# A change to a kernel

A Trainium2 kernel in raw Bass. Each change is traced through the code before it is run; then its result is given, and at the end why.

## The inputs

From the reference program:

~~~python
kernel_name = 'mk_dlrm_tower_d1_rec_r8_ae8b43'
~~~

The reference program's inputs, by name, type and shape:

~~~text
dense_ctx: float32 [512, 16]
ids: int32 [512, 39]
tbl_0: float32 [12500, 16]
tbl_1: float32 [12500, 16]
tbl_2: float32 [1000, 16]
tbl_3: float32 [1250, 16]
tbl_4: float32 [1250, 16]
tbl_5: float32 [1000, 16]
tbl_6: float32 [1250, 16]
tbl_7: float32 [125000, 16]
tbl_8: float32 [125000, 16]
tbl_9: float32 [1000, 16]
tbl_10: float32 [125000, 16]
tbl_11: float32 [125000, 16]
tbl_12: float32 [1250, 16]
tbl_13: float32 [125000, 16]
tbl_14: float32 [1250, 16]
tbl_15: float32 [1000, 16]
tbl_16: float32 [1250, 16]
tbl_17: float32 [12500, 16]
tbl_18: float32 [1000, 16]
tbl_19: float32 [12500, 16]
tbl_20: float32 [125000, 16]
tbl_21: float32 [1250, 16]
tbl_22: float32 [1250, 16]
tbl_23: float32 [12500, 16]
tbl_24: float32 [1000, 16]
tbl_25: float32 [1000, 16]
tbl_26: float32 [12500, 16]
tbl_27: float32 [1250, 16]
tbl_28: float32 [12500, 16]
tbl_29: float32 [125000, 16]
tbl_30: float32 [125000, 16]
tbl_31: float32 [12500, 16]
tbl_32: float32 [125000, 16]
tbl_33: float32 [125000, 16]
tbl_34: float32 [1250, 16]
tbl_35: float32 [12500, 16]
tbl_36: float32 [12500, 16]
tbl_37: float32 [1250, 16]
tbl_38: float32 [1000, 16]
W_top1: float32 [400, 512]
b_top1: float32 [512]
W_top2: float32 [512, 256]
b_top2: float32 [256]
W_top3: float32 [256, 1]
L0_rec_W0: float32 [128, 1521]
L0_rec_b0: float32 [128]
L0_rec_W1: float32 [128, 4992]
L0_rec_b1: float32 [128]
L0_rec_W2: float32 [128, 4992]
L0_rec_b2: float32 [128]
~~~

## The kernel

This version passes the check below.

~~~python
from contextlib import ExitStack
import numpy as np
import concourse.bass as bass
from concourse import mybir
F32 = mybir.dt.float32
I32 = mybir.dt.int32
ALU = mybir.AluOpType
ACT = mybir.ActivationFunctionType
AX_X = mybir.AxisListType.X
VOCABS = [12500, 12500, 1000, 1250, 1250, 1000, 1250, 125000, 125000, 1000, 125000, 125000, 1250,
          125000, 1250, 1000, 1250, 12500, 1000, 12500, 125000, 1250, 1250, 12500, 1000, 1000, 12500,
          1250, 12500, 125000, 125000, 12500, 125000, 125000, 1250, 12500, 12500, 1250, 1000]
B, FIELDS, D, H = 512, 39, 16, 128
CTX = 16
N1, N2 = 512, 256
COLS = B * D
CW = 512
CHUNKS = COLS // CW
CB = CW // D
HALF_CHUNKS = CHUNKS // 2
HB = B // 2
BLK_B = 128 // D
BLKS = CW // 128
SHIFTS = FIELDS // 2 + 1
SPT = 128 // FIELDS
PK = SPT * FIELDS
QT = -(-SHIFTS // SPT)
QT_LAST = (SHIFTS - (QT - 1) * SPT) * FIELDS
X_ROWS = SPT * QT - 1 + FIELDS
DUP = X_ROWS - FIELDS
GT = 4
L0_TILES = [GT, QT - GT]
L1_TILES = [GT] * (FIELDS // GT) + [FIELDS % GT]
L0G, L1G = len(L0_TILES), len(L1_TILES)
PER_CHUNK = L0G + L1G
XS, PS = 4, 3
FPG = 128 // CB
GATHERS = -(-FIELDS // FPG)
DUP_G = DUP // FPG
def needed(count):
    return not isinstance(count, int) or count > 0
def first_tile(k):
    return k * GT
def l0_index(m, k):
    return k if isinstance(m, int) and m == 0 else L0G + PER_CHUNK * (m - 1) + k
def l1_index(n, k, last):
    return L0G + PER_CHUNK * n + (0 if last else L0G) + k
def slot_of(kind, k, last, ring):
    index = L0G + k if kind == 0 else L0G + L0G + k
    if kind == 1 and last:
        index = L0G + PER_CHUNK * (CHUNKS - 1) + k
    return index % ring
def l1_loads_before(n, k, last):
    slot = slot_of(1, k, last, XS)
    regular = sum(slot_of(1, i, False, XS) == slot for i in range(L1G))
    own = sum(slot_of(1, i, last, XS) == slot for i in range(k + 1))
    return n * regular + own
assert PER_CHUNK % XS == 0 and PER_CHUNK % PS == 0 and L0G == 2 and CHUNKS % 2 == 0
def build(nc, ids, bases, tables, x_rows, w0a, w0b, w1, w2, biases, ctx_in, wt1, wt1c, bt1, wt2, bt2, wt3,
          ident_in, mask_in, out):
    with ExitStack() as stack:
        def sb(name, shape, dt=F32):
            return stack.enter_context(nc.sbuf_tensor(name, shape, dt))
        def ps(name):
            return stack.enter_context(nc.psum_tensor(name, [128, 512], F32))
        def sem(name):
            return stack.enter_context(nc.semaphore(name))
        ids_sb = sb("ids_sb", [128, CHUNKS, GATHERS], I32)
        bases_sb = sb("bases_sb", [128, GATHERS], I32)
        index = sb("index", [128, CHUNKS, GATHERS], I32)
        rows_now = sb("rows_now", [128, 2, GATHERS], I32)
        passed = sb("passed", [128, 1], I32)
        emb = sb("emb", [128, 2, GATHERS, D])
        w0_sb = sb("w0_sb", [PK, QT, H])
        w0b_sb = sb("w0b_sb", [PK, QT, H])
        w1_sb = sb("w1_sb", [128, FIELDS, H])
        w2_sb = sb("w2_sb", [128, FIELDS, H])
        bias_sb = sb("bias_sb", [128, 3])
        bias2d = sb("bias2d", [128, 1])
        wt1_sb = sb("wt1_sb", [128, 3, N1])
        wt1c_sb = sb("wt1c_sb", [CTX, N1])
        bt1_sb = sb("bt1_sb", [128, N1 // 128])
        wt2_sb = sb("wt2_sb", [128, N1 // 128, N2])
        bt2_sb = sb("bt2_sb", [128, N2 // 128])
        wt3_sb = sb("wt3_sb", [128, N2 // 128])
        ctx_sb = sb("ctx_sb", [CTX, B])
        ident = sb("ident", [128, 128])
        mask = sb("mask", [128, BLK_B])
        factors = sb("factors", [128, XS, GT, CW])
        products = sb("products", [128, PS, GT, CW])
        rows3 = sb("rows3", [PK, CW])
        xrow = sb("xrow", [FIELDS, CW])
        x1 = sb("x1", [128, CW])
        x2 = sb("x2", [128, CW])
        x2t = sb("x2t", [128, BLKS, 128])
        diag = sb("diag", [128, BLKS, FIELDS, BLK_B])
        g_sb = sb("g_sb", [128, FIELDS, HB])
        z = sb("z", [128, 3, B])
        h1 = factors[:, 0, :, :]
        h2 = factors[:, 1, 0:N2 // 128, :]
        y_sb = sb("y_sb", [1, B])
        quad_ps, cubic_ps, xt_ps, x2t_ps = ps("quad_ps"), ps("cubic_ps"), ps("xt_ps"), ps("x2t_ps")
        g_ps = [ps("g_ps0"), ps("g_ps1")]
        z3_ps, y_ps = ps("z3_ps"), ps("y_ps")
        ids_loaded, index_ready = sem("ids_loaded"), sem("index_ready")
        rows_picked = sem("rows_picked")
        gathered, xd_written = sem("gathered"), sem("xd_written")
        w0_loaded, w1_loaded, late_loaded, small_loaded = (
            sem("w0_loaded"), sem("w1_loaded"), sem("late_loaded"), sem("small_loaded"))
        w0_ready, bias_ready = sem("w0_ready"), sem("bias_ready")
        shift_loaded = [sem(f"shift_loaded{i}") for i in range(XS)]
        xb_loaded = [sem(f"xb_loaded{i}") for i in range(XS)]
        rows3_loaded, xrow_loaded = sem("rows3_loaded"), sem("xrow_loaded")
        products_ready, groups_done = sem("products_ready"), sem("groups_done")
        quad_ready, x1_stored = sem("quad_ready"), sem("x1_stored")
        cubic_ready, x2_stored = sem("cubic_ready"), sem("x2_stored")
        xt_ready, diag_built = sem("xt_ready"), sem("diag_built")
        x2t_ready, x2t_stored = sem("x2t_ready"), sem("x2t_stored")
        g_ready, g_stored = sem("g_ready"), sem("g_stored")
        z1_summed, z2_summed = sem("z1_summed"), sem("z2_summed")
        z3_ready, z3_stored = sem("z3_ready"), sem("z3_stored")
        mlp_ready, mlp_stored = sem("mlp_ready"), sem("mlp_stored")
        out_written = sem("out_written")
        block = stack.enter_context(nc.Block())
        @block.gpsimd
        def _(pool):
            pool.wait_ge(ids_loaded, 32)
            for m in range(CHUNKS):
                last = nc.gpsimd.tensor_tensor(index[:, m, :], ids_sb[:, m, :], bases_sb[:, :], ALU.add)
            last.then_inc(index_ready, 1)
            pool.wait_ge(index_ready, 1)
            def gather(m, buf):
                nc.gpsimd.tensor_copy(rows_now[:, buf, :], index[:, m, :] if isinstance(m, int)
                                      else index[:, bass.ds(m, 1), :].rearrange("p a g -> p (a g)")
                                      ).then_inc(rows_picked, 1)
                pool.wait_ge(rows_picked, m + 1)
                nc.gpsimd.tensor_tensor(passed[:, :], index[:, 0, 0:1], index[:, 0, 0:1], ALU.add)
                for g in range(GATHERS):
                    parts = CB * min(FPG, FIELDS - g * FPG)
                    nc.gpsimd.indirect_dma_start(
                        out=emb[0:parts, buf, g, :], out_offset=None, in_=tables[:, :],
                        in_offset=bass.IndirectOffsetOnAxis(ap=rows_now[0:parts, buf, g:g + 1], axis=0),
                    ).then_inc(gathered, 16)
                pool.wait_ge(gathered, 16 * GATHERS * (m + 1))
            gather(0, 0)
            gather(1, 1)
            with pool.Fori(2, CHUNKS) as m:
                pool.wait_ge(xd_written, 16 * 2 * FPG * m)
                gather(m, 1)
        @block.sync
        def _(sp):
            def write_x(m, buf):
                sp.wait_ge(gathered, 16 * GATHERS * (m + 1))
                for f in range(FPG):
                    full = GATHERS - 1 + (f < FIELDS - FPG * (GATHERS - 1))
                    src = emb[CB * f:CB * (f + 1), buf, 0:full, :]
                    for row, count in ((f, full), (FIELDS + f, DUP_G)):
                        dst = x_rows[row:row + FPG * (count - 1) + 1:FPG, bass.ds(m * CW, CW)]
                        sp.dma_start(dst.rearrange("g (b d) -> b g d", d=D), src[:, 0:count, :]
                                     ).then_inc(xd_written, 16)
            def load_l0(m):
                sp.wait_ge(xd_written, 16 * 2 * FPG * (m + 1))
                if not (isinstance(m, int) and m == 0):
                    sp.wait_ge(products_ready, l0_index(m - 1, L0G - 1) + 1)
                for s in range(SPT):
                    sp.dma_start(rows3[FIELDS * s:FIELDS * (s + 1), :], x_rows[0:FIELDS, bass.ds(m * CW, CW)]
                                 ).then_inc(rows3_loaded, 16)
                for k, tiles in enumerate(L0_TILES):
                    slot = slot_of(0, k, False, XS) if not (isinstance(m, int) and m == 0) else k
                    if needed(l0_index(m, k) - XS + 1):
                        sp.wait_ge(products_ready, l0_index(m, k) - XS + 1)
                    for s in range(SPT):
                        row = SPT * first_tile(k) + s
                        for t in range(tiles):
                            sp.dma_start(factors[FIELDS * s:FIELDS * (s + 1), slot, t, :],
                                         x_rows[row + SPT * t:row + SPT * t + FIELDS, bass.ds(m * CW, CW)]
                                         ).then_inc(shift_loaded[slot], 16)
            def load_l1(n, last):
                for k, tiles in enumerate(L1_TILES):
                    slot = slot_of(1, k, last, XS)
                    if needed(l1_index(n, k, last) - XS + 1):
                        sp.wait_ge(products_ready, l1_index(n, k, last) - XS + 1)
                    j = first_tile(k)
                    src = x_rows[j:j + tiles, bass.ds(n * CW, CW)].partition_broadcast(128)
                    sp.dma_start(factors[:, slot, 0:tiles, :], src).then_inc(xb_loaded[slot], 16)
            def load_xrow(c):
                if not (isinstance(c, int) and c == 0):
                    sp.wait_ge(groups_done, l1_index(c, 0, False) + 1)
                sp.dma_start(xrow[:, :], x_rows[0:FIELDS, bass.ds(c * CW, CW)]).then_inc(xrow_loaded, 16)
            sp.dma_start(ids_sb[:, :, :], ids).then_inc(ids_loaded, 16)
            sp.dma_start(bases_sb[:, :], bases).then_inc(ids_loaded, 16)
            sp.dma_start(w0_sb[:, :, :], w0a).then_inc(w0_loaded, 16)
            sp.dma_start(w0b_sb[:, :, :], w0b).then_inc(w0_loaded, 16)
            sp.dma_start(bias_sb[:, :], biases).then_inc(small_loaded, 16)
            sp.dma_start(ident[:, :], ident_in).then_inc(small_loaded, 16)
            sp.dma_start(mask[:, :], mask_in).then_inc(small_loaded, 16)
            sp.dma_start(w1_sb[:, :, :], w1).then_inc(w1_loaded, 16)
            write_x(0, 0)
            load_l0(0)
            write_x(1, 1)
            def body(n, first=False, last=False):
                if not last:
                    load_l0(n + 1)
                if first:
                    for dst, src in ((w2_sb, w2), (wt1_sb, wt1), (wt1c_sb, wt1c), (bt1_sb, bt1), (wt2_sb, wt2),
                                     (bt2_sb, bt2), (wt3_sb, wt3), (ctx_sb, ctx_in)):
                        sp.dma_start(dst[tuple([slice(None)] * len(dst.shape))], src).then_inc(late_loaded, 16)
                else:
                    load_xrow(n - 1)
                load_l1(n, last)
            body(0, first=True)
            write_x(2, 1)
            with sp.Fori(1, HALF_CHUNKS) as n:
                body(n)
                write_x(n + 2, 1)
            body(HALF_CHUNKS)
            write_x(HALF_CHUNKS + 2, 1)
            with sp.Fori(HALF_CHUNKS + 1, CHUNKS - 2) as n:
                body(n)
                write_x(n + 2, 1)
            body(CHUNKS - 2)
            body(CHUNKS - 1, last=True)
            load_xrow(CHUNKS - 1)
            sp.wait_ge(mlp_stored, N1 // 128 + N2 // 128 + 1)
            sp.dma_start(out, y_sb[:, :]).then_inc(out_written, 16)
            sp.wait_ge(out_written, 16)
        @block.vector
        def _(dve):
            dve.wait_ge(w0_loaded, 32)
            nc.vector.tensor_tensor(w0_sb[:, :, :], w0_sb[:, :, :], w0b_sb[:, :, :], ALU.add
                                    ).then_inc(w0_ready, 1)
            dve.wait_ge(small_loaded, 48)
            nc.vector.tensor_scalar(bias2d[:, :], bias_sb[:, 2:3], float(D), None, ALU.mult
                                    ).then_inc(bias_ready, 1)
            def multiply_l0(m):
                start = isinstance(m, int) and m == 0
                dve.wait_ge(rows3_loaded, 16 * SPT * (m + 1))
                for k, tiles in enumerate(L0_TILES):
                    index = l0_index(m, k)
                    xs, pslot = (k, k) if start else (slot_of(0, k, False, XS), slot_of(0, k, False, PS))
                    if needed(index - PS + 1):
                        dve.wait_ge(groups_done, index - PS + 1)
                    dve.wait_ge(shift_loaded[xs], 16 * SPT * tiles * ((m + 1) if start else m))
                    nc.vector.tensor_tensor(
                        products[0:PK, pslot, 0:tiles, :], factors[0:PK, xs, 0:tiles, :],
                        rows3[:, None, :].to_broadcast([PK, tiles, CW]), ALU.mult).then_inc(products_ready, 1)
            def multiply_l1(n, last, k):
                index = l1_index(n, k, last)
                xs, pslot = slot_of(1, k, last, XS), slot_of(1, k, last, PS)
                tiles = L1_TILES[k]
                dve.wait_ge(xb_loaded[xs], 16 * l1_loads_before(n, k, last))
                dve.wait_ge(groups_done, index - PS + 1)
                nc.vector.tensor_tensor(
                    products[:, pslot, 0:tiles, :], factors[:, xs, 0:tiles, :],
                    x1[:, None, :].to_broadcast([128, tiles, CW]), ALU.mult).then_inc(products_ready, 1)
            def sum_d(z_row, c, src, signal):
                nc.vector.tensor_reduce(z[:, z_row, bass.ds(c * CB, CB)], src.rearrange("p (b d) -> p b d", d=D),
                                        AX_X, ALU.add).then_inc(signal, 1)
            def sum_x2(c):
                dve.wait_ge(x2_stored, c + 1)
                sum_d(1, c, x2[:, :], z2_summed)
            def body(n, first=False, last=False):
                if not last:
                    multiply_l0(n + 1)
                if not first:
                    sum_x2(n - 1)
                dve.wait_ge(x1_stored, n + 1)
                for k in range(L1G):
                    multiply_l1(n, last, k)
                    if k == 2:
                        sum_d(0, n, x1[:, :], z1_summed)
            multiply_l0(0)
            body(0, first=True)
            with dve.Fori(1, HALF_CHUNKS) as n:
                body(n)
            body(HALF_CHUNKS)
            with dve.Fori(HALF_CHUNKS + 1, CHUNKS - 1) as n:
                body(n)
            body(CHUNKS - 1, last=True)
            sum_x2(CHUNKS - 1)
        @block.tensor
        def _(pe):
            def layer0(m):
                start = isinstance(m, int) and m == 0
                if start:
                    pe.wait_ge(w0_ready, 1)
                else:
                    pe.wait_ge(x1_stored, m)
                for k, tiles in enumerate(L0_TILES):
                    pslot = k if start else slot_of(0, k, False, PS)
                    pe.wait_ge(products_ready, l0_index(m, k) + 1)
                    for t in range(tiles):
                        tile = first_tile(k) + t
                        parts = PK if tile < QT - 1 else QT_LAST
                        mm = nc.tensor.matmul(quad_ps[:, :], w0_sb[0:parts, tile, :],
                                              products[0:parts, pslot, t, :],
                                              start=(tile == 0), stop=(tile == QT - 1))
                        if t == tiles - 1 and k == 0:
                            mm.then_inc(groups_done, 1)
                mm.then_inc(groups_done, 1)
            def layer1(n, last, k):
                pslot = slot_of(1, k, last, PS)
                pe.wait_ge(products_ready, l1_index(n, k, last) + 1)
                for t in range(L1_TILES[k]):
                    j = first_tile(k) + t
                    mm = nc.tensor.matmul(cubic_ps[:, :], w1_sb[:, j, :], products[:, pslot, t, :],
                                          start=(j == 0), stop=(j == FIELDS - 1))
                mm.then_inc(groups_done, 1)
            def transposes(c):
                pe.wait_ge(xrow_loaded, 16 * (c + 1))
                pe.wait_ge(x2_stored, c + 1)
                for i in range(BLKS):
                    mm = nc.tensor.transpose(x2t_ps[:, 128 * i:128 * (i + 1)],
                                             x2[:, 128 * i:128 * (i + 1)], ident[:, :])
                mm.then_inc(x2t_ready, 1)
                for i in range(BLKS):
                    mm = nc.tensor.transpose(xt_ps[:, FIELDS * i:FIELDS * (i + 1)],
                                             xrow[:, 128 * i:128 * (i + 1)], ident[0:FIELDS, 0:FIELDS])
                mm.then_inc(xt_ready, 1)
            def g_block(c, i):
                if i == 0:
                    pe.wait_ge(diag_built, c + 1)
                    pe.wait_ge(x2t_stored, c + 1)
                if i >= 2:
                    pe.wait_ge(g_stored, BLKS * c + i - 1)
                nc.tensor.matmul(g_ps[i % 2][:, 0:FIELDS * BLK_B], x2t[:, i, :],
                                 diag[:, i, :, :].rearrange("p j b -> p (j b)"),
                                 start=True, stop=True).then_inc(g_ready, 1)
            def layer2(half):
                pe.wait_ge(g_stored, BLKS * HALF_CHUNKS * (half + 1))
                for j in range(FIELDS):
                    mm = nc.tensor.matmul(z3_ps[:, 0:HB], w2_sb[:, j, :], g_sb[:, j, :],
                                          start=(j == 0), stop=(j == FIELDS - 1))
                mm.then_inc(z3_ready, 1)
            def body(n, first=False, last=False, then=None):
                if not last:
                    layer0(n + 1)
                if not first:
                    transposes(n - 1)
                else:
                    pe.wait_ge(w1_loaded, 16)
                for k in range(L1G):
                    if k == 0 and not first:
                        pe.wait_ge(x2_stored, n)
                    layer1(n, last, k)
                    if not first and 2 <= k < 2 + BLKS:
                        g_block(n - 1, k - 2)
                    if k == 8 and then is not None:
                        then()
            pe.wait_ge(small_loaded, 48)
            layer0(0)
            body(0, first=True)
            with pe.Fori(1, HALF_CHUNKS) as n:
                body(n)
            pe.wait_ge(late_loaded, 16 * 8)
            body(HALF_CHUNKS, then=lambda: layer2(0))
            with pe.Fori(HALF_CHUNKS + 1, CHUNKS - 1) as n:
                body(n)
            body(CHUNKS - 1, last=True)
            transposes(CHUNKS - 1)
            for i in range(BLKS):
                g_block(CHUNKS - 1, i)
            layer2(1)
            banks = [quad_ps, cubic_ps, xt_ps, x2t_ps]
            pe.wait_ge(z1_summed, CHUNKS)
            pe.wait_ge(z2_summed, CHUNKS)
            for mt in range(N1 // 128):
                cols = slice(128 * mt, 128 * (mt + 1))
                nc.tensor.matmul(banks[mt][:, :], wt1_sb[:, 0, cols], z[:, 0, :], start=True, stop=False)
                nc.tensor.matmul(banks[mt][:, :], wt1_sb[:, 1, cols], z[:, 1, :], start=False, stop=False)
                nc.tensor.matmul(banks[mt][:, :], wt1c_sb[:, cols], ctx_sb[:, :], start=False, stop=False)
            pe.wait_ge(z3_stored, 2)
            for mt in range(N1 // 128):
                nc.tensor.matmul(banks[mt][:, :], wt1_sb[:, 2, 128 * mt:128 * (mt + 1)], z[:, 2, :],
                                 start=False, stop=True).then_inc(mlp_ready, 1)
            for mt in range(N2 // 128):
                for kt in range(N1 // 128):
                    if mt == 0:
                        pe.wait_ge(mlp_stored, kt + 1)
                    mm = nc.tensor.matmul(g_ps[mt][:, :], wt2_sb[:, kt, 128 * mt:128 * (mt + 1)], h1[:, kt, :],
                                          start=(kt == 0), stop=(kt == N1 // 128 - 1))
                mm.then_inc(mlp_ready, 1)
            for kt in range(N2 // 128):
                pe.wait_ge(mlp_stored, N1 // 128 + kt + 1)
                mm = nc.tensor.matmul(y_ps[0:1, :], wt3_sb[:, kt:kt + 1], h2[:, kt, :],
                                      start=(kt == 0), stop=(kt == N2 // 128 - 1))
            mm.then_inc(mlp_ready, 1)
        @block.scalar
        def _(act):
            def store_x1(m):
                if not (isinstance(m, int) and m == 0):
                    act.wait_ge(products_ready, l1_index(m - 1, L1G - 1, False) + 1)
                    act.wait_ge(z1_summed, m)
                act.wait_ge(groups_done, l0_index(m, L0G - 1) + 1)
                nc.scalar.activation(x1[:, :], quad_ps[:, :], ACT.Identity, bias=bias_sb[:, 0:1]
                                     ).then_inc(x1_stored, 1)
            def store_x2(c, last=False):
                act.wait_ge(groups_done, l1_index(c, L1G - 1, last) + 1)
                nc.scalar.activation(x2[:, :], cubic_ps[:, :], ACT.Identity, bias=bias_sb[:, 1:2]
                                     ).then_inc(x2_stored, 1)
            def build_diag(c):
                act.wait_ge(xt_ready, c + 1)
                src = xt_ps[:, 0:BLKS * FIELDS].rearrange("p (i j) -> p i j", j=FIELDS)
                for b in range(BLK_B):
                    last = nc.scalar.activation(diag[:, :, :, b], src, ACT.Copy, scale=mask[:, b:b + 1])
                last.then_inc(diag_built, 1)
                act.wait_ge(x2t_ready, c + 1)
                nc.scalar.copy(x2t[:, :, :], x2t_ps[:, :].rearrange("p (i k) -> p i k", k=128)
                               ).then_inc(x2t_stored, 1)
            def store_g(c, half, i):
                act.wait_ge(g_ready, BLKS * c + i + 1)
                nc.scalar.copy(g_sb[:, :, bass.ds(c * CB + (i * BLK_B - half * HB), BLK_B)],
                               g_ps[i % 2][:, 0:FIELDS * BLK_B].rearrange("p (j b) -> p j b", b=BLK_B)
                               ).then_inc(g_stored, 1)
            def store_z3(half):
                act.wait_ge(z3_ready, half + 1)
                nc.scalar.activation(z[:, 2, HB * half:HB * (half + 1)], z3_ps[:, 0:HB], ACT.Identity,
                                     bias=bias2d[:, :]).then_inc(z3_stored, 1)
            def body(n, half, first=False, last=False):
                if not first:
                    store_x2(n - 1)
                    build_diag(n - 1)
                    for i in range(BLKS):
                        store_g(n - 1, half, i)
                if not last:
                    store_x1(n + 1)
            act.wait_ge(small_loaded, 48)
            act.wait_ge(bias_ready, 1)
            store_x1(0)
            body(0, 0, first=True)
            with act.Fori(1, HALF_CHUNKS) as n:
                body(n, 0)
            body(HALF_CHUNKS, 0)
            store_z3(0)
            with act.Fori(HALF_CHUNKS + 1, CHUNKS - 1) as n:
                body(n, 1)
            body(CHUNKS - 1, 1, last=True)
            store_x2(CHUNKS - 1, last=True)
            build_diag(CHUNKS - 1)
            for i in range(BLKS):
                store_g(CHUNKS - 1, 1, i)
            store_z3(1)
            banks = [quad_ps, cubic_ps, xt_ps, x2t_ps]
            for mt in range(N1 // 128):
                act.wait_ge(mlp_ready, mt + 1)
                nc.scalar.activation(h1[:, mt, :], banks[mt][:, :], ACT.Relu, bias=bt1_sb[:, mt:mt + 1]
                                     ).then_inc(mlp_stored, 1)
            for mt in range(N2 // 128):
                act.wait_ge(mlp_ready, N1 // 128 + mt + 1)
                nc.scalar.activation(h2[:, mt, :], g_ps[mt][:, :], ACT.Relu, bias=bt2_sb[:, mt:mt + 1]
                                     ).then_inc(mlp_stored, 1)
            act.wait_ge(mlp_ready, N1 // 128 + N2 // 128 + 1)
            nc.scalar.copy(y_sb[:, :], y_ps[0:1, :]).then_inc(mlp_stored, 1)
def kernel(**inputs):
    import concourse.bacc as bacc
    from concourse.bass_utils import run_bass_kernel_spmd
    a = {k: np.asarray(v) for k, v in inputs.items()}
    ids = np.zeros((GATHERS * FPG, B), np.int32)
    ids[:FIELDS] = a["ids"].T
    ids = ids.reshape(GATHERS, FPG, CHUNKS, CB).transpose(1, 3, 2, 0).reshape(128, CHUNKS, GATHERS)
    first = np.zeros(GATHERS * FPG, np.int32)
    first[:FIELDS] = np.concatenate([[0], np.cumsum(VOCABS)[:-1]])
    bases = np.repeat(first.reshape(GATHERS, FPG).T, CB, axis=0)
    tables = np.concatenate([a[f"tbl_{f}"] for f in range(FIELDS)], axis=0)
    w0 = a["L0_rec_W0"].reshape(H, FIELDS, FIELDS)
    j = np.arange(FIELDS)[None, :, None]
    s = np.arange(SPT)[:, None, None] + SPT * np.arange(QT)[None, None, :]
    k = (j + s) % FIELDS
    j = np.broadcast_to(j, k.shape)
    w0a = w0[:, j, k].transpose(1, 2, 3, 0).reshape(PK, QT, H)
    w0b = w0[:, k, j].transpose(1, 2, 3, 0).reshape(PK, QT, H).copy()
    w0b[:FIELDS, 0] = 0
    by_j = lambda w: w.reshape(H, FIELDS, H).transpose(2, 1, 0)
    mask = (np.arange(128)[:, None] // D == np.arange(BLK_B)[None, :]).astype(np.float32)
    arrays = {
        "ids": ids, "bases": bases, "tables": tables, "w0a": w0a, "w0b": w0b,
        "w1": by_j(a["L0_rec_W1"]), "w2": by_j(a["L0_rec_W2"]),
        "biases": np.stack([a[f"L0_rec_b{i}"] for i in range(3)], axis=1),
        "ctx_in": a["dense_ctx"].T,
        "wt1": a["W_top1"][:3 * 128].reshape(3, 128, N1).transpose(1, 0, 2), "wt1c": a["W_top1"][3 * 128:],
        "bt1": a["b_top1"].reshape(N1 // 128, 128).T,
        "wt2": a["W_top2"].reshape(N1 // 128, 128, N2).transpose(1, 0, 2),
        "bt2": a["b_top2"].reshape(N2 // 128, 128).T, "wt3": a["W_top3"].reshape(N2 // 128, 128).T,
        "ident_in": np.eye(128, dtype=np.float32), "mask_in": mask,
    }
    arrays = {f"{k}_dram": np.ascontiguousarray(v) for k, v in arrays.items()}
    nc = bacc.Bacc("TRN2", target_bir_lowering=False, num_devices=1)
    aps = {n.removesuffix("_dram"): nc.dram_tensor(n, v.shape, mybir.dt.from_np(v.dtype), kind="ExternalInput").ap()
           for n, v in arrays.items()}
    aps["x_rows"] = nc.dram_tensor("x_rows", (X_ROWS, COLS), F32, kind="Internal").ap()
    aps["out"] = nc.dram_tensor("out_dram", (1, B), F32, kind="ExternalOutput").ap()
    build(nc, **aps)
    r = run_bass_kernel_spmd(nc, [arrays], core_ids=[0])
    return r.results[0]["out_dram"].reshape(B, 1)
~~~

## The check

Each version is built for the chip and then run in the instruction-level simulator with its race detector on. The run must end, and the outputs must be finite and agree with the reference within bounds. A version can fail by a data race, a semaphore race, a deadlock, NaN or inf, wrong values, a read of memory that it has not written, or a refusal by the build. The simulator fills memory that was never written with NaN and refuses most reads of bytes that still belong to an earlier tile.

## Change 1, to the kernel above

~~~diff
--- before.py
+++ after.py
@@ -3,6 +3,7 @@
 import concourse.bass as bass
 from concourse import mybir
 F32 = mybir.dt.float32
+F32R = mybir.dt.float32r
 I32 = mybir.dt.int32
 ALU = mybir.AluOpType
 ACT = mybir.ActivationFunctionType
@@ -33,7 +34,10 @@
 L1_TILES = [GT] * (FIELDS // GT) + [FIELDS % GT]
 L0G, L1G = len(L0_TILES), len(L1_TILES)
 PER_CHUNK = L0G + L1G
-XS, PS = 4, 3
+XS, PS, HS = 4, 3, 2
+SPLIT = 2
+SPLIT_J = [j for j in range(FIELDS) if j % GT < SPLIT]
+NATIVE_J = [j for j in range(FIELDS) if j % GT >= SPLIT]
 FPG = 128 // CB
 GATHERS = -(-FIELDS // FPG)
 DUP_G = DUP // FPG
@@ -55,8 +59,9 @@
     regular = sum(slot_of(1, i, False, XS) == slot for i in range(L1G))
     own = sum(slot_of(1, i, last, XS) == slot for i in range(k + 1))
     return n * regular + own
+assert L1G % HS == 0 and min(L1_TILES) >= SPLIT
 assert PER_CHUNK % XS == 0 and PER_CHUNK % PS == 0 and L0G == 2 and CHUNKS % 2 == 0
-def build(nc, ids, bases, tables, x_rows, w0a, w0b, w1, w2, biases, ctx_in, wt1, wt1c, bt1, wt2, bt2, wt3,
+def build(nc, ids, bases, tables, x_rows, w0a, w0b, w1n, w1s, w2, biases, ctx_in, wt1, wt1c, bt1, wt2, bt2, wt3,
           ident_in, mask_in, out):
     with ExitStack() as stack:
         def sb(name, shape, dt=F32):
@@ -72,18 +77,15 @@
         passed = sb("passed", [128, 1], I32)
         emb = sb("emb", [128, 2, GATHERS, D])
         w0_sb = sb("w0_sb", [PK, QT, H])
-        w0b_sb = sb("w0b_sb", [PK, QT, H])
-        w1_sb = sb("w1_sb", [128, FIELDS, H])
+        w1_sb = sb("w1_sb", [128, len(NATIVE_J), H])
+        w1_hi = sb("w1_hi", [128, len(SPLIT_J), H], F32R)
+        w1_lo = sb("w1_lo", [128, len(SPLIT_J), H], F32R)
         w2_sb = sb("w2_sb", [128, FIELDS, H])
         bias_sb = sb("bias_sb", [128, 3])
         bias2d = sb("bias2d", [128, 1])
-        wt1_sb = sb("wt1_sb", [128, 3, N1])
-        wt1c_sb = sb("wt1c_sb", [CTX, N1])
         bt1_sb = sb("bt1_sb", [128, N1 // 128])
-        wt2_sb = sb("wt2_sb", [128, N1 // 128, N2])
         bt2_sb = sb("bt2_sb", [128, N2 // 128])
         wt3_sb = sb("wt3_sb", [128, N2 // 128])
-        ctx_sb = sb("ctx_sb", [CTX, B])
         ident = sb("ident", [128, 128])
         mask = sb("mask", [128, BLK_B])
         factors = sb("factors", [128, XS, GT, CW])
@@ -92,13 +94,25 @@
         xrow = sb("xrow", [FIELDS, CW])
         x1 = sb("x1", [128, CW])
         x2 = sb("x2", [128, CW])
-        x2t = sb("x2t", [128, BLKS, 128])
-        diag = sb("diag", [128, BLKS, FIELDS, BLK_B])
+        halves_hi = sb("halves_hi", [128, HS, SPLIT, CW], F32R)
+        halves_lo = sb("halves_lo", [128, HS, SPLIT, CW], F32R)
+        x2t_hi = sb("x2t_hi", [128, CW], F32R)
+        x2t_lo = sb("x2t_lo", [128, CW], F32R)
+        xt_hi = sb("xt_hi", [128, BLKS * FIELDS], F32R)
+        xt_lo = sb("xt_lo", [128, BLKS * FIELDS])
+        diag_hi = sb("diag_hi", [128, BLKS, FIELDS, BLK_B], F32R)
+        diag_lo = sb("diag_lo", [128, BLKS, FIELDS, BLK_B], F32R)
         g_sb = sb("g_sb", [128, FIELDS, HB])
         z = sb("z", [128, 3, B])
+        w0b_sb = g_sb[0:PK, 0:QT, 0:H]
+        w1s_sb = g_sb[:, QT:QT + len(SPLIT_J), 0:H]
         h1 = factors[:, 0, :, :]
         h2 = factors[:, 1, 0:N2 // 128, :]
-        y_sb = sb("y_sb", [1, B])
+        y_sb = factors[0:1, 1, 2, :]
+        ctx_sb = factors[0:CTX, 1, 3, :]
+        wt1_sb = products[:, 0, 0:3, :]
+        wt1c_sb = products[0:CTX, 0, 3, :]
+        wt2_sb = products[:, 1, 0:N1 * N2 // 128 // CW, :].rearrange("p a (t n) -> p (a t) n", n=N2)
         quad_ps, cubic_ps, xt_ps, x2t_ps = ps("quad_ps"), ps("cubic_ps"), ps("xt_ps"), ps("x2t_ps")
         g_ps = [ps("g_ps0"), ps("g_ps1")]
         z3_ps, y_ps = ps("z3_ps"), ps("y_ps")
@@ -108,6 +122,11 @@
         w0_loaded, w1_loaded, late_loaded, small_loaded = (
             sem("w0_loaded"), sem("w1_loaded"), sem("late_loaded"), sem("small_loaded"))
         w0_ready, bias_ready = sem("w0_ready"), sem("bias_ready")
+        w1_hi_ready, w1_lo_ready = sem("w1_hi_ready"), sem("w1_lo_ready")
+        hi_ready, lo_ready = sem("hi_ready"), sem("lo_ready")
+        xt_hi_ready, xt_lo_ready = sem("xt_hi_ready"), sem("xt_lo_ready")
+        x2t_hi_ready, x2t_lo_ready = sem("x2t_hi_ready"), sem("x2t_lo_ready")
+        mlp_loaded = sem("mlp_loaded")
         shift_loaded = [sem(f"shift_loaded{i}") for i in range(XS)]
         xb_loaded = [sem(f"xb_loaded{i}") for i in range(XS)]
         rows3_loaded, xrow_loaded = sem("rows3_loaded"), sem("xrow_loaded")
@@ -115,7 +134,7 @@
         quad_ready, x1_stored = sem("quad_ready"), sem("x1_stored")
         cubic_ready, x2_stored = sem("cubic_ready"), sem("x2_stored")
         xt_ready, diag_built = sem("xt_ready"), sem("diag_built")
-        x2t_ready, x2t_stored = sem("x2t_ready"), sem("x2t_stored")
+        x2t_ready = sem("x2t_ready")
         g_ready, g_stored = sem("g_ready"), sem("g_stored")
         z1_summed, z2_summed = sem("z1_summed"), sem("z2_summed")
         z3_ready, z3_stored = sem("z3_ready"), sem("z3_stored")
@@ -194,7 +213,8 @@
             sp.dma_start(bias_sb[:, :], biases).then_inc(small_loaded, 16)
             sp.dma_start(ident[:, :], ident_in).then_inc(small_loaded, 16)
             sp.dma_start(mask[:, :], mask_in).then_inc(small_loaded, 16)
-            sp.dma_start(w1_sb[:, :, :], w1).then_inc(w1_loaded, 16)
+            sp.dma_start(w1s_sb, w1s).then_inc(w1_loaded, 16)
+            sp.dma_start(w1_sb[:, :, :], w1n).then_inc(w1_loaded, 16)
             write_x(0, 0)
             load_l0(0)
             write_x(1, 1)
@@ -202,9 +222,9 @@
                 if not last:
                     load_l0(n + 1)
                 if first:
-                    for dst, src in ((w2_sb, w2), (wt1_sb, wt1), (wt1c_sb, wt1c), (bt1_sb, bt1), (wt2_sb, wt2),
-                                     (bt2_sb, bt2), (wt3_sb, wt3), (ctx_sb, ctx_in)):
-                        sp.dma_start(dst[tuple([slice(None)] * len(dst.shape))], src).then_inc(late_loaded, 16)
+                    sp.dma_start(w2_sb[:, :, :], w2).then_inc(late_loaded, 16)
+                    for dst, src in ((bt1_sb, bt1), (bt2_sb, bt2), (wt3_sb, wt3)):
+                        sp.dma_start(dst[:, :], src).then_inc(late_loaded, 16)
                 else:
                     load_xrow(n - 1)
                 load_l1(n, last)
@@ -221,17 +241,23 @@
             body(CHUNKS - 2)
             body(CHUNKS - 1, last=True)
             load_xrow(CHUNKS - 1)
+            sp.wait_ge(groups_done, l1_index(CHUNKS - 1, L1G - 1, True) + 1)
+            for dst, src in ((wt1_sb, wt1), (wt1c_sb, wt1c), (wt2_sb, wt2), (ctx_sb, ctx_in)):
+                sp.dma_start(dst, src).then_inc(mlp_loaded, 16)
             sp.wait_ge(mlp_stored, N1 // 128 + N2 // 128 + 1)
             sp.dma_start(out, y_sb[:, :]).then_inc(out_written, 16)
             sp.wait_ge(out_written, 16)
         @block.vector
         def _(dve):
             dve.wait_ge(w0_loaded, 32)
-            nc.vector.tensor_tensor(w0_sb[:, :, :], w0_sb[:, :, :], w0b_sb[:, :, :], ALU.add
+            nc.vector.tensor_tensor(w0_sb[:, :, :], w0_sb[:, :, :], w0b_sb, ALU.add
                                     ).then_inc(w0_ready, 1)
             dve.wait_ge(small_loaded, 48)
             nc.vector.tensor_scalar(bias2d[:, :], bias_sb[:, 2:3], float(D), None, ALU.mult
                                     ).then_inc(bias_ready, 1)
+            dve.wait_ge(w1_hi_ready, 1)
+            nc.vector.tensor_tensor(w1_lo[:, :, :], w1s_sb, w1_hi[:, :, :].bitcast(F32), ALU.subtract
+                                    ).then_inc(w1_lo_ready, 1)
             def multiply_l0(m):
                 start = isinstance(m, int) and m == 0
                 dve.wait_ge(rows3_loaded, 16 * SPT * (m + 1))
@@ -253,6 +279,19 @@
                 nc.vector.tensor_tensor(
                     products[:, pslot, 0:tiles, :], factors[:, xs, 0:tiles, :],
                     x1[:, None, :].to_broadcast([128, tiles, CW]), ALU.mult).then_inc(products_ready, 1)
+            def low_half(n, last, k):
+                pslot = slot_of(1, k, last, PS)
+                dve.wait_ge(hi_ready, L1G * n + k + 1)
+                nc.vector.tensor_tensor(
+                    halves_lo[:, k % HS, :, :], products[:, pslot, 0:SPLIT, :],
+                    halves_hi[:, k % HS, :, :].bitcast(F32), ALU.subtract).then_inc(lo_ready, 1)
+            def low_halves_g(c):
+                dve.wait_ge(x2t_hi_ready, c + 1)
+                nc.vector.tensor_tensor(x2t_lo[:, :], x2t_ps[:, :], x2t_hi[:, :].bitcast(F32), ALU.subtract
+                                        ).then_inc(x2t_lo_ready, 1)
+                dve.wait_ge(xt_hi_ready, c + 1)
+                nc.vector.tensor_tensor(xt_lo[:, :], xt_ps[:, 0:BLKS * FIELDS], xt_hi[:, :].bitcast(F32),
+                                        ALU.subtract).then_inc(xt_lo_ready, 1)
             def sum_d(z_row, c, src, signal):
                 nc.vector.tensor_reduce(z[:, z_row, bass.ds(c * CB, CB)], src.rearrange("p (b d) -> p b d", d=D),
                                         AX_X, ALU.add).then_inc(signal, 1)
@@ -267,8 +306,13 @@
                 dve.wait_ge(x1_stored, n + 1)
                 for k in range(L1G):
                     multiply_l1(n, last, k)
+                    if k >= 1:
+                        low_half(n, last, k - 1)
                     if k == 2:
+                        if not first:
+                            low_halves_g(n - 1)
                         sum_d(0, n, x1[:, :], z1_summed)
+                low_half(n, last, L1G - 1)
             multiply_l0(0)
             body(0, first=True)
             with dve.Fori(1, HALF_CHUNKS) as n:
@@ -278,6 +322,7 @@
                 body(n)
             body(CHUNKS - 1, last=True)
             sum_x2(CHUNKS - 1)
+            low_halves_g(CHUNKS - 1)
         @block.tensor
         def _(pe):
             def layer0(m):
@@ -301,10 +346,21 @@
             def layer1(n, last, k):
                 pslot = slot_of(1, k, last, PS)
                 pe.wait_ge(products_ready, l1_index(n, k, last) + 1)
-                for t in range(L1_TILES[k]):
+                for t in range(SPLIT, L1_TILES[k]):
                     j = first_tile(k) + t
-                    mm = nc.tensor.matmul(cubic_ps[:, :], w1_sb[:, j, :], products[:, pslot, t, :],
-                                          start=(j == 0), stop=(j == FIELDS - 1))
+                    nc.tensor.matmul(cubic_ps[:, :], w1_sb[:, NATIVE_J.index(j), :], products[:, pslot, t, :],
+                                     start=(k == 0 and t == SPLIT), stop=False)
+                pe.wait_ge(hi_ready, L1G * n + k + 1)
+                for t in range(SPLIT):
+                    js = SPLIT_J.index(first_tile(k) + t)
+                    for w in (w1_hi, w1_lo):
+                        nc.tensor.matmul(cubic_ps[:, :], w[:, js, :], halves_hi[:, k % HS, t, :],
+                                         start=False, stop=False)
+                pe.wait_ge(lo_ready, L1G * n + k + 1)
+                for t in range(SPLIT):
+                    js = SPLIT_J.index(first_tile(k) + t)
+                    mm = nc.tensor.matmul(cubic_ps[:, :], w1_hi[:, js, :], halves_lo[:, k % HS, t, :],
+                                          start=False, stop=(k == L1G - 1 and t == SPLIT - 1))
                 mm.then_inc(groups_done, 1)
             def transposes(c):
                 pe.wait_ge(xrow_loaded, 16 * (c + 1))
@@ -320,12 +376,14 @@
             def g_block(c, i):
                 if i == 0:
                     pe.wait_ge(diag_built, c + 1)
-                    pe.wait_ge(x2t_stored, c + 1)
+                    pe.wait_ge(x2t_lo_ready, c + 1)
                 if i >= 2:
                     pe.wait_ge(g_stored, BLKS * c + i - 1)
-                nc.tensor.matmul(g_ps[i % 2][:, 0:FIELDS * BLK_B], x2t[:, i, :],
-                                 diag[:, i, :, :].rearrange("p j b -> p (j b)"),
-                                 start=True, stop=True).then_inc(g_ready, 1)
+                for step, (w, x) in enumerate(((x2t_hi, diag_hi), (x2t_lo, diag_hi), (x2t_hi, diag_lo))):
+                    mm = nc.tensor.matmul(g_ps[i % 2][:, 0:FIELDS * BLK_B], w[:, 128 * i:128 * (i + 1)],
+                                          x[:, i, :, :].rearrange("p j b -> p (j b)"),
+                                          start=(step == 0), stop=(step == 2))
+                mm.then_inc(g_ready, 1)
             def layer2(half):
                 pe.wait_ge(g_stored, BLKS * HALF_CHUNKS * (half + 1))
                 for j in range(FIELDS):
@@ -338,21 +396,22 @@
                 if not first:
                     transposes(n - 1)
                 else:
-                    pe.wait_ge(w1_loaded, 16)
+                    pe.wait_ge(w1_loaded, 32)
+                    pe.wait_ge(w1_lo_ready, 1)
                 for k in range(L1G):
                     if k == 0 and not first:
                         pe.wait_ge(x2_stored, n)
                     layer1(n, last, k)
-                    if not first and 2 <= k < 2 + BLKS:
-                        g_block(n - 1, k - 2)
-                    if k == 8 and then is not None:
+                    if not first and 4 <= k < 4 + BLKS:
+                        g_block(n - 1, k - 4)
+                    if k == 9 and then is not None:
                         then()
             pe.wait_ge(small_loaded, 48)
             layer0(0)
             body(0, first=True)
             with pe.Fori(1, HALF_CHUNKS) as n:
                 body(n)
-            pe.wait_ge(late_loaded, 16 * 8)
+            pe.wait_ge(late_loaded, 16 * 4)
             body(HALF_CHUNKS, then=lambda: layer2(0))
             with pe.Fori(HALF_CHUNKS + 1, CHUNKS - 1) as n:
                 body(n)
@@ -362,6 +421,7 @@
                 g_block(CHUNKS - 1, i)
             layer2(1)
             banks = [quad_ps, cubic_ps, xt_ps, x2t_ps]
+            pe.wait_ge(mlp_loaded, 64)
             pe.wait_ge(z1_summed, CHUNKS)
             pe.wait_ge(z2_summed, CHUNKS)
             for mt in range(N1 // 128):
@@ -398,15 +458,23 @@
                 act.wait_ge(groups_done, l1_index(c, L1G - 1, last) + 1)
                 nc.scalar.activation(x2[:, :], cubic_ps[:, :], ACT.Identity, bias=bias_sb[:, 1:2]
                                      ).then_inc(x2_stored, 1)
-            def build_diag(c):
+            def high_halves_g(c):
+                act.wait_ge(x2t_ready, c + 1)
+                nc.scalar.copy(x2t_hi[:, :], x2t_ps[:, :]).then_inc(x2t_hi_ready, 1)
                 act.wait_ge(xt_ready, c + 1)
-                src = xt_ps[:, 0:BLKS * FIELDS].rearrange("p (i j) -> p i j", j=FIELDS)
+                nc.scalar.copy(xt_hi[:, :], xt_ps[:, 0:BLKS * FIELDS]).then_inc(xt_hi_ready, 1)
+            def build_diag(dst, src):
+                src = src.rearrange("p (i j) -> p i j", j=FIELDS)
                 for b in range(BLK_B):
-                    last = nc.scalar.activation(diag[:, :, :, b], src, ACT.Copy, scale=mask[:, b:b + 1])
-                last.then_inc(diag_built, 1)
-                act.wait_ge(x2t_ready, c + 1)
-                nc.scalar.copy(x2t[:, :, :], x2t_ps[:, :].rearrange("p (i k) -> p i k", k=128)
-                               ).then_inc(x2t_stored, 1)
+                    last = nc.scalar.activation(dst[:, :, :, b], src, ACT.Copy, scale=mask[:, b:b + 1])
+                return last
+            def high_half(n, last, k):
+                act.wait_ge(products_ready, l1_index(n, k, last) + 1)
+                if not (isinstance(n, int) and n == 0 and k < HS):
+                    before = l1_index(n, k - HS, last) if k >= HS else l1_index(n - 1, k - HS + L1G, False)
+                    act.wait_ge(groups_done, before + 1)
+                nc.scalar.copy(halves_hi[:, k % HS, :, :], products[:, slot_of(1, k, last, PS), 0:SPLIT, :]
+                               ).then_inc(hi_ready, 1)
             def store_g(c, half, i):
                 act.wait_ge(g_ready, BLKS * c + i + 1)
                 nc.scalar.copy(g_sb[:, :, bass.ds(c * CB + (i * BLK_B - half * HB), BLK_B)],
@@ -419,15 +487,28 @@
             def body(n, half, first=False, last=False):
                 if not first:
                     store_x2(n - 1)
-                    build_diag(n - 1)
-                    for i in range(BLKS):
-                        store_g(n - 1, half, i)
+                for k in range(L1G):
+                    high_half(n, last, k)
+                    if not first:
+                        if k == 1:
+                            high_halves_g(n - 1)
+                        if k == 2:
+                            act.wait_ge(xt_hi_ready, n)
+                            build_diag(diag_hi, xt_hi[:, :].bitcast(F32))
+                        if k == 3:
+                            act.wait_ge(xt_lo_ready, n)
+                            build_diag(diag_lo, xt_lo[:, :]).then_inc(diag_built, 1)
+                        if 6 <= k < 6 + BLKS:
+                            store_g(n - 1, half, k - 6)
                 if not last:
                     store_x1(n + 1)
             act.wait_ge(small_loaded, 48)
+            act.wait_ge(w1_loaded, 32)
+            nc.scalar.copy(w1_hi[:, :, :], w1s_sb).then_inc(w1_hi_ready, 1)
             act.wait_ge(bias_ready, 1)
             store_x1(0)
             body(0, 0, first=True)
+            act.wait_ge(w1_lo_ready, 1)
             with act.Fori(1, HALF_CHUNKS) as n:
                 body(n, 0)
             body(HALF_CHUNKS, 0)
@@ -436,7 +517,11 @@
                 body(n, 1)
             body(CHUNKS - 1, 1, last=True)
             store_x2(CHUNKS - 1, last=True)
-            build_diag(CHUNKS - 1)
+            high_halves_g(CHUNKS - 1)
+            act.wait_ge(xt_hi_ready, CHUNKS)
+            build_diag(diag_hi, xt_hi[:, :].bitcast(F32))
+            act.wait_ge(xt_lo_ready, CHUNKS)
+            build_diag(diag_lo, xt_lo[:, :]).then_inc(diag_built, 1)
             for i in range(BLKS):
                 store_g(CHUNKS - 1, 1, i)
             store_z3(1)
@@ -474,7 +559,7 @@
     mask = (np.arange(128)[:, None] // D == np.arange(BLK_B)[None, :]).astype(np.float32)
     arrays = {
         "ids": ids, "bases": bases, "tables": tables, "w0a": w0a, "w0b": w0b,
-        "w1": by_j(a["L0_rec_W1"]), "w2": by_j(a["L0_rec_W2"]),
+        "w1n": by_j(a["L0_rec_W1"])[:, NATIVE_J], "w1s": by_j(a["L0_rec_W1"])[:, SPLIT_J], "w2": by_j(a["L0_rec_W2"]),
         "biases": np.stack([a[f"L0_rec_b{i}"] for i in range(3)], axis=1),
         "ctx_in": a["dense_ctx"].T,
         "wt1": a["W_top1"][:3 * 128].reshape(3, 128, N1).transpose(1, 0, 2), "wt1c": a["W_top1"][3 * 128:],
~~~

### Trace

1. The diff in order:
- Constants: F32R, HS=2, SPLIT=2, SPLIT_J, NATIVE_J.
- `build` takes w1n and w1s.
- SBUF: w1 is divided into w1_sb, w1_hi, w1_lo. New are halves_hi/lo, x2t_hi/lo, xt_hi/lo, diag_hi/lo. w0b and w1s alias g_sb; y and ctx alias factors; wt1, wt1c, wt2 alias products.
- Semaphores: nine added, x2t_stored removed.
- SP: w1s and w1n loads, four late loads, four MLP loads after the last group.
- DVE: w1_lo, low_half, low_halves_g.
- PE: layer1 mixes native and split tiles; g_block uses three products and moves to k=4..7; layer2(0) moves to k=9.
- ACT: w1_hi, high_half, high_halves_g, two diag builds, store_g at k=6..9.
- Host: W1 is sliced by the two lists.

2. Constants. CHUNKS=16, L1_TILES is nine 4s and a 3, L1G=10, PER_CHUNK=12. SPLIT_J has 20 entries; NATIVE_J has 9·2+1=19, ending in 38. At k=9, `range(SPLIT, 3)` gives t=2, j=38, which is in NATIVE_J. `start=(k == 0 and t == SPLIT)` is the chunk's first matmul into cubic_ps, and the stop falls on k=9, t=1. Every j is covered once, a split j as hi·hi, lo·hi and hi·lo.

3. Space, in bytes per partition. The ids through emb take 2684, w0 3584, w1_sb/hi/lo 30208, w2 19968, small tensors 592. Factors take 32768, products 24576, rows3/xrow/x1/x2 8192, halves 16384. The x2t halves take 4096, xt 1248, diag 9984, g_sb 39936, z 6144. The total is 200364, against the roughly 208 KiB (212992) that the Trainium skill's SBUF page gives as usable. It fits, with about 12 KiB left.

4. Does store_g overwrite w0b or w1s in g_sb early? The first store_g is in ACT body(1). Before that loop stands `act.wait_ge(w1_lo_ready, 1)`, so DVE has finished reading w1s. The w0b read ends with w0_ready, which PE awaits before the groups that store_x1(0) awaits. The regions are rows 0..6 and 7..26, disjoint. ACT's w1_hi copy of w1s waits `w1_loaded, 32`, the full count of two DMAs. Closed by the wait before the loop.

5. Startup cycle? DVE increments bias_ready before it waits on w1_hi_ready. ACT issues w1_hi before waiting on bias_ready, and store_x1(0) needs multiply_l0(0), which follows w1_lo. w1_lo needs only the loads and ACT's copy. No loop forms.

6. Halves ring, slots k%2. high_half(n,k) waits for group k-2, or for k<2 the previous chunk's group k+8. For n=1, k=0: before = l1_index(0,8)=12, wait 13; index 12 is that group since l1_index(0,0)=4. At n=15 with last, k=0 uses l1_index(14,8,False)=180, wait 181, right; k=2 uses l1_index(15,0,True)=182, wait 183. The low slot is written after hi_ready for the same k, so PE's old read is ordered through ACT. L1G is even, so the parity holds across chunks.

7. Products slots now have three readers. DVE reuses a slot after `groups_done, index - PS + 1`. PE's increment for a group comes after its hi_ready and lo_ready waits, so ACT's and DVE's reads of that slot precede it.

8. Deadlock in the steady body, n=5. DVE does multiply(0), multiply(1), low(0), multiply(2), low(1), low_halves_g(4). multiply(2) needs the group just before layer1(0), which is layer0's. ACT does high(0), high(1), high_halves_g(4), high(2), diag_hi, high(3), diag_lo. high(2) needs group 0, hence low(0), issued before multiply(2). low_halves_g needs transposes(4), which PE runs before layer1(0), and xrow, which SP loads before load_l1(5). high(3) needs multiply(3), after low_halves_g; nothing in that chain needs high(3). g_block(0) at PE k=4 needs diag_built from ACT k=3.

9. The later part: g_block(2) at PE k=6 waits for store_g(0), which ACT issues after high(6); layer1(6) has had high(6) already. layer1(7) needs high(7), issued after store_g(0), whose g_ready came at PE k=4. multiply(8) needs group 5, free of any later ACT work. At n=8, layer2(0) after k=9 waits g_stored 32, and store_g(7,3) is at ACT k=9 after high(9). store_z3(0) then stands before any half-1 write of g_sb. The queues advance.

10. Transpose banks. Are xt_ps and x2t_ps overwritten while DVE reads them, now that x2t_stored is gone? g_block(c,0) waits `x2t_lo_ready, c + 1`, and x2t_lo follows x2t_hi. diag_built follows ACT's `xt_lo_ready` wait. transposes(c+1) come after on PE. ACT and DVE read one bank in turn, through x2t_hi_ready and xt_hi_ready; ACT on xt_ps beside DVE on x2t_ps is two banks. The PSUM page of the Trainium skill makes even two concurrent reads of one bank a collision, so this turn-taking matters, and it is there.

11. x2t_hi, diag and xt rewrites. store_g(c-1,3) waited for g_ready before ACT starts high_halves_g(c). ACT waited xt_lo_ready before overwriting xt_hi. DVE overwrites xt_lo after xt_hi_ready of the new chunk, hence after the old diag_built chain. Ordered. g_ps banks: diag_built(c) follows the earlier stores on ACT.

12. MLP aliases. SP waits groups_done ≥ l1_index(15,9,True)+1 = 2+180+9+1=192; the total is 32+160=192. All products and factors readers precede that. wt1 fills slot 0 tiles 0..2 and wt1c tile 3; wt2 fills slot 1 tiles 0..1, viewed as [128,4,256]. h2 takes factors slot 1 tiles 0..1, y tile 2, ctx tile 3: disjoint. PE waits `mlp_loaded, 64`. load_xrow(15) waits 185, below 192. Before PE reuses xt_ps and x2t_ps, layer2(1) has waited g_stored 64.

13. Operands. All float32r matmul inputs are written as F32R by ACT or DVE; moving widths are 512 and 312, output fp32. Both operands of each are F32R. The DVE subtractions have at most one PSUM input, and SBUF inputs start at partition 0. The Trainium skill does not say how float32r rounds; the lo terms carry what hi drops, so values should stay near fp32.

14. Nothing found breaks. The riskiest new access is the store into g_sb over the staged w0b and w1s, closed by `act.wait_ge(w1_lo_ready, 1)`; next is the reuse of x2t_ps, closed by `pe.wait_ge(x2t_lo_ready, c + 1)`. The remaining doubt is a builder rule on float32r. The forecast is a pass.

Verdict before the run: it passes the check (chance of passing: 80 in 100).

### Result

The version passed the check.

## Why change 1 passed

A near version failed with a data race:

~~~text
RaceCondition: Single-core race (core 0)
READ(xt_hi) without proper synchronization with prior op WRITE(xt_hi) which is Activation instruction #18, but this READ is only synchronized with Activation instructions through #15.
Prior Instruction I-2574 : ACT TensorCopy wait:S[xt_ready]>=R[Activation_Activation___fori_2544_i_snap_2547] out=[dt.float32r@xt_hi_set:[[156, 128], [1, 156]]] in=[dt.float32@xt_ps_set:[[512, 128], [1, 156]]]  update:S[xt_hi_ready]++1
Current Instruction I-2580 : ACT Activation out=[dt.float32r@diag_hi_set:[[1248, 128], [8, 156]]] in=[dt.float32@xt_hi_set:[[156, 128], [1, 156]], 0, dt.float32@mask_set:[[8, 128], [1, 1]], 0] func=ActivationFunctionType.Copy 
~~~

From that version to this one:

~~~diff
--- before.py
+++ after.py
@@ -494,4 +494,5 @@
                             high_halves_g(n - 1)
                         if k == 2:
+                            act.wait_ge(xt_hi_ready, n)
                             build_diag(diag_hi, xt_hi[:, :].bitcast(F32))
                         if k == 3:
@@ -518,4 +519,5 @@
             store_x2(CHUNKS - 1, last=True)
             high_halves_g(CHUNKS - 1)
+            act.wait_ge(xt_hi_ready, CHUNKS)
             build_diag(diag_hi, xt_hi[:, :].bitcast(F32))
             act.wait_ge(xt_lo_ready, CHUNKS)
~~~

Change 1 makes ACT read back a buffer that it writes itself. `high_halves_g(n - 1)` issues `nc.scalar.copy(xt_hi[:, :], xt_ps[:, 0:BLKS * FIELDS])`, and at k == 2 `build_diag(diag_hi, xt_hi[:, :].bitcast(F32))` reads it on the same engine. The line that orders the pair is `act.wait_ge(xt_hi_ready, n)`; chunk n-1's copy brings the semaphore to n. After the last loop, `act.wait_ge(xt_hi_ready, CHUNKS)` does the same with 16.

The near version lacks these two lines. Its message names the loop pair: I-2574, the TensorCopy into xt_hi that updates xt_hi_ready, and I-2580, the Activation reading xt_hi into diag_hi, synchronized only through instruction #15 when the write is #18.

The nearby waits do not cover it. `high_half(n, last, 2)` waits on `products_ready` and `groups_done`, and DVE issues that multiply before `low_halves_g`. `act.wait_ge(xt_lo_ready, n)` would imply the copy's completion, but it stands at k == 3.

The deciding rule comes from the message: program order on ACT does not order a read after a write. The Trainium skill's VectorE page agrees, reporting stale same-engine reads for VectorE and for a ScalarE accumulator output. This pair on a chip: not run. The tail pair without its wait: not run.

The trace in hindsight. The recounts agree: 200364 bytes, waits of 13, 181, 183 and 185, 192 groups, `g_stored` 32 and 64. But the trace never tests the pair that the near version fails on. Step 8 lists diag_hi between high(2) and high(3) without asking what orders its read of xt_hi after ACT's own copy; step 11 treats only the overwriting of xt_hi in the next chunk. Step 14 names the g_sb staging and x2t_ps as riskiest, so the closing line `act.wait_ge(xt_hi_ready, n)` goes unmentioned. Steps 4, 6 to 10 and 12 close the cross-engine risks from the code. The result settles step 14's doubt about a builder rule on float32r, and step 13's about its values within the check's bounds.

To carry over. When a change makes one engine write an intermediate and then read it back on the same queue, find a wait on a count that follows the write's completion, or an explicit drain, before the read, in the loop and in the tail. A wait placed after the read, or one on a count that does not itself follow the write's completion, does not order the pair.
